# A change to a kernel

A Trainium2 kernel in Tile for eight cores. Each change is traced through the code before it is run; then its result is given, and at the end why.

## The inputs

From the reference program:

~~~python
kernel_name = 'mk_perceiver_d1_seqx_r4_888383'
~~~

The reference program's inputs, by name, type and shape, before any split over the cores:

~~~text
x: bfloat16 [8, 64, 512]
ctx_1024: bfloat16 [8, 1601, 256]
L0_xattn_Wq: bfloat16 [512, 2048]
L0_xattn_Wk: bfloat16 [256, 2048]
L0_xattn_Wv: bfloat16 [256, 2048]
L0_xattn_Wo: bfloat16 [2048, 512]
L0_xattn_gq: bfloat16 [128]
L0_xattn_gk: bfloat16 [128]
L0_attn_w_attn: bfloat16 [512, 1536]
L0_attn_b_attn: bfloat16 [1536]
L0_attn_w_proj: bfloat16 [512, 512]
L0_attn_b_proj: bfloat16 [512]
L0_ffn_w_gate_up: bfloat16 [4096, 512]
L0_ffn_w_proj: bfloat16 [512, 2048]
~~~

## The kernel

This version passes the check below.

~~~python
import concourse.bass as bass
import concourse.tile as tile
from concourse import mybir
from concourse.masks import make_identity
F32 = mybir.dt.float32
BF = mybir.dt.bfloat16
AF = mybir.ActivationFunctionType
ALU = mybir.AluOpType
AX = mybir.AxisListType
ALL = ("core_a", "core_b", "hbm")
NT = 13
NTOK = 1601
NG = 4
RLAST = NTOK - 12 * 128
def input_shard_spec():
    return {
        "x": (ALL, None, None),
        "ctx_1024": (ALL, None, None),
        "L0_ffn_w_gate_up": (ALL, None),
        "L0_ffn_w_proj": (None, ALL),
    }
def rows(t):
    return 128 if t < NT - 1 else RLAST
def kernel(tc, ins, outs):
    nc = tc.nc
    V, S, P, T, SY = nc.vector, nc.scalar, nc.gpsimd, nc.tensor, nc.sync
    out = outs[0]
    x, ctx = ins["x"], ins["ctx_1024"]
    S.preload_act_table_set("natural_log_exp_and_others")
    with tc.sbuf_pool(name="w", bufs=1) as w, tc.sbuf_pool(name="rot", bufs=2) as rot:
        early_cm = tc.sbuf_pool(name="early", bufs=1)
        early = early_cm.__enter__()
        ct = w.tile([128, NT, 256], BF, name="ct")
        wk = w.tile([128, 2, 2048], BF, name="wk")
        wq = early.tile([128, 4, 2048], BF, name="wq")
        wv = w.tile([128, 2, 2048], BF, name="wv")
        wo = w.tile([128, 16, 512], BF, name="wo")
        wa = w.tile([128, 4, 1536], BF, name="wa")
        wpa = w.tile([128, 4, 512], BF, name="wpa")
        wraw = early.tile([128, 3072], BF, name="wraw")
        xin = w.tile([128, 256], BF, name="xin")
        prow = w.tile([10, 128], BF, name="prow")
        bvB = w.tile([128, 256], BF, name="bvB")
        bpB = w.tile([128, 256], BF, name="bpB")
        wk_src = ins["L0_xattn_Wk"][:, :].rearrange("(k p) n -> p k n", p=128)
        wq_src = ins["L0_xattn_Wq"][:, :].rearrange("(k p) n -> p k n", p=128)
        def ld_wk(g):
            SY.dma_start(out=wk[:, :, g * 512:g * 512 + 512], in_=wk_src[:, :, g * 512:g * 512 + 512])
        def ld_wq(g):
            SY.dma_start(out=wq[:, :, g * 512:g * 512 + 512], in_=wq_src[:, :, g * 512:g * 512 + 512])
        def ld_ct(a, b):
            SY.dma_start(out=ct[:, a:b, :], in_=ctx[0, a * 128:b * 128, :].rearrange("(t p) c -> p t c", p=128))
        ld_ct(0, 4)
        ld_wk(0)
        for hf in range(2):
            S.dma_start(out=xin[hf * 64:hf * 64 + 64, :], in_=x[0, :, hf * 256:hf * 256 + 256])
        S.dma_start(out=prow[0:8, :], in_=ins["L0_attn_b_attn"][0:1024].rearrange("(r f) -> r f", f=128))
        S.dma_start(out=prow[8:9, :], in_=ins["L0_xattn_gq"][:].unsqueeze(0))
        S.dma_start(out=prow[9:10, :], in_=ins["L0_xattn_gk"][:].unsqueeze(0))
        ld_ct(4, 8)
        ld_ct(8, 12)
        SY.dma_start(out=ct[0:RLAST, 12, :], in_=ctx[0, 1536:1601, :])
        ld_wq(0)
        ld_wk(1)
        SY.dma_start(out=wraw[:, 0:2048].rearrange("p (r n) -> p r n", r=4), in_=ins["L0_ffn_w_gate_up"][:, :].rearrange("(r p) n -> p r n", p=128))
        SY.dma_start(out=wraw[:, 2048:3072].rearrange("p (r n) -> p r n", r=4), in_=ins["L0_ffn_w_proj"][:, :].rearrange("(r p) n -> p r n", p=128))
        ld_wq(1)
        ld_wk(2)
        ld_wq(2)
        ld_wk(3)
        ld_wq(3)
        SY.dma_start(out=wv[:], in_=ins["L0_xattn_Wv"][:, :].rearrange("(k p) n -> p k n", p=128))
        SY.dma_start(out=wo[:], in_=ins["L0_xattn_Wo"][:, :].rearrange("(k p) n -> p k n", p=128))
        SY.dma_start(out=wa[:], in_=ins["L0_attn_w_attn"][:, :].rearrange("(k p) n -> p k n", p=128))
        SY.dma_start(out=wpa[:], in_=ins["L0_attn_w_proj"][:, :].rearrange("(k p) n -> p k n", p=128))
        for hf in range(2):
            SY.dma_start(out=bvB[hf * 64:hf * 64 + 64, :], in_=ins["L0_attn_b_attn"][1024 + hf * 256:1280 + hf * 256].unsqueeze(0).broadcast_to([64, 256]))
            SY.dma_start(out=bpB[hf * 64:hf * 64 + 64, :], in_=ins["L0_attn_b_proj"][hf * 256:hf * 256 + 256].unsqueeze(0).broadcast_to([64, 256]))
        ident = w.tile([128, 128], BF, name="ident")
        identf = w.tile([128, 128], F32, name="identf")
        ones = w.tile([128, 128], BF, name="ones")
        pair = w.tile([128, 128], F32, name="pair")
        mask = w.tile([128, 64], F32, name="mask")
        eps5 = w.tile([128, 1], F32, name="eps5")
        epsf = w.tile([128, 1], F32, name="epsf")
        V.memset(ones[:], 1.0)
        V.memset(eps5[:], 1e-5)
        V.memset(epsf[:], 1.1920929e-07)
        make_identity(nc, identf[:])
        P.tensor_copy(ident[:], identf[:])
        V.tensor_scalar(pair[:, 0:64], identf[:, 0:64], 0.5, None, ALU.mult)
        V.scalar_tensor_tensor(pair[:, 0:64], identf[:, 64:128], 0.5, pair[:, 0:64], ALU.mult, ALU.add)
        V.tensor_copy(pair[:, 64:128], pair[:, 0:64])
        P.memset(mask[:], 0.0)
        for hf in range(2):
            P.affine_select(out=mask[hf * 64:hf * 64 + 64, :], in_=mask[hf * 64:hf * 64 + 64, :], compare_op=ALU.is_ge, fill=-1e30, base=0, pattern=[[-1, 64]], channel_multiplier=1)
        ctT = w.tile([128, 2, NT * 128], BF, name="ctT")
        pcol = w.tile([128, 10], F32, name="pcol")
        gvec = w.tile([128, 1], F32, name="gvec")
        X = w.tile([128, 256], F32, name="X")
        qT = w.tile([128, 16, 64], BF, name="qT")
        OT = w.tile([128, 16, 64], BF, name="OT")
        SH = w.tile([128, 3072], BF, name="SH")
        def layernorm_T(pool, src, tag):
            st = w.tile([128, 6], F32, name="st" + tag)
            mv = w.tile([128, 2], F32, name="mv" + tag)
            tot = w.tile([128, 3], F32, name="tot" + tag)
            xn = w.tile([128, 256], BF, name="xn" + tag)
            xT = w.tile([128, 2, 128], BF, name="xT" + tag)
            V.bn_stats(st[:], src)
            V.bn_aggr(mv[:], st[:])
            V.scalar_tensor_tensor(mv[:, 1:2], mv[:, 0:1], mv[:, 0:1], mv[:, 1:2], ALU.mult, ALU.add)
            ps = pool.tile([128, 2], F32, name="lnps" + tag, tag="K")
            T.matmul(ps[:], pair[:], mv[:], start=True, stop=True)
            V.tensor_copy(tot[:, 0:2], ps[:])
            V.tensor_tensor(tot[:, 2:3], tot[:, 0:1], tot[:, 0:1], ALU.mult)
            V.tensor_tensor(tot[:, 2:3], tot[:, 1:2], tot[:, 2:3], ALU.subtract)
            S.activation(tot[:, 2:3], tot[:, 2:3], AF.Ln, bias=eps5[:])
            S.activation(tot[:, 2:3], tot[:, 2:3], AF.Exp, scale=-0.5)
            V.tensor_scalar(xn[:], src, tot[:, 0:1], tot[:, 2:3], ALU.subtract, ALU.mult)
            pt = pool.tile([128, 2, 128], BF, name="lnpt" + tag, tag="K")
            for j in range(2):
                T.transpose(pt[:, j, :], xn[:, j * 128:j * 128 + 128], ident[:])
            V.tensor_copy(xT[:], pt[:])
            return xT
        with tc.psum_pool(name="pA", bufs=1) as pA, tc.manual_schedule(engines={mybir.EngineType.PE, mybir.EngineType.Activation, mybir.EngineType.DVE}):
            class KP:
                @staticmethod
                def tile(shape, dt, name, tag="K"):
                    return pA.tile(shape, dt, name=name, tag=tag, bufs=3)
            ss = pA.tile([128, NG, NT, 4], F32, name="ss")
            px = pA.tile([128, 256], F32, name="px")
            V.memset(ss[:], 1.0)
            V.tensor_copy(X[:], xin[:])
            def ctx_T(b):
                n = 4 if b < 3 else 1
                pt = KP.tile([128, 2, 512], BF, name="ctp")
                for t in range(n):
                    tt = b * 4 + t
                    for c in range(2):
                        T.transpose(pt[:, c, t * 128:t * 128 + rows(tt)], ct[0:rows(tt), tt, c * 128:c * 128 + 128], ident[0:rows(tt), 0:rows(tt)])
                ncol = 512 if b < 3 else RLAST
                V.tensor_copy(ctT[:, :, b * 512:b * 512 + ncol], pt[:, :, 0:ncol])
            NS = NG * 3
            kTs, kSs, kTt, kSt, prs, rks = {}, {}, {}, {}, {}, {}
            Ut, acc = {}, {}
            def gc(s):
                return s // 3, s % 3
            def k_unit(s, hh):
                g, c = gc(s)
                h = g * 4 + hh
                if hh == 0:
                    kTs[s] = rot.tile([128, 4, 512], BF, name="kT", bufs=3)
                    kSs[s] = rot.tile([128, 4, 512], BF, name="kS", bufs=2)
                ps = KP.tile([128, 512], F32, name="kps")
                for kt in range(2):
                    T.matmul(ps[:], wk[:, kt, h * 128:h * 128 + 128], ctT[:, kt, c * 512:c * 512 + 512], start=kt == 0, stop=kt == 1)
                S.activation(kSs[s][:, hh, :], ps[:], AF.Square)
                V.tensor_copy(kTs[s][:, hh, :], ps[:])
            def k_tail(g):
                kTt[g] = rot.tile([128, 4, RLAST], BF, name="kTt", bufs=2)
                kSt[g] = rot.tile([128, 4, RLAST], BF, name="kSt", bufs=2)
                ps = KP.tile([128, 4, RLAST], F32, name="kps4")
                for hh in range(4):
                    h = g * 4 + hh
                    for kt in range(2):
                        T.matmul(ps[:, hh, :], wk[:, kt, h * 128:h * 128 + 128], ctT[:, kt, 1536:NTOK], start=kt == 0, stop=kt == 1)
                S.activation(kSt[g][:], ps[:], AF.Square)
                V.tensor_copy(kTt[g][:], ps[:])
            def tiles(s):
                g, c = gc(s)
                return list(range(c * 4, c * 4 + (5 if c == 2 else 4)))
            def kslice(main, tail, s, t, hh):
                g, c = gc(s)
                if t == 12:
                    return tail[g][:, hh, :]
                return main[s][:, hh, (t % 4) * 128:(t % 4) * 128 + 128]
            def sumsq(s):
                g, c = gc(s)
                for t in tiles(s):
                    for hh in range(4):
                        T.matmul(ss[0:rows(t), g, t, hh:hh + 1], kslice(kSs, kSt, s, t, hh), ones[:, 0:1], start=True, stop=True)
            def rk_act(s):
                g, c = gc(s)
                n = len(tiles(s))
                rks[s] = rot.tile([128, 5, 4], F32, name="rk", bufs=3)
                S.activation(rks[s][:, 0:n], ss[:, g, c * 4:c * 4 + n], AF.Ln, bias=eps5[:], scale=1.0 / 128)
                S.activation(rks[s][:, 0:n], rks[s][:, 0:n], AF.Exp, scale=-0.5)
            sps = {}
            def score(s, j):
                g, c = gc(s)
                ts = [12] if j == 2 else [c * 4 + j * 2, c * 4 + j * 2 + 1]
                n, r = len(ts), rows(ts[0])
                if j == 0:
                    prs[s] = rot.tile([128, 5, 256], BF, name="pr", bufs=4)
                sc = pA.tile([128, 2, 4, 64], F32, name="sc", tag="sc", bufs=2)
                for u, t in enumerate(ts):
                    for hh in range(4):
                        T.matmul(sc[0:r, u, hh, :], kslice(kTs, kTt, s, t, hh), qT[:, g * 4 + hh, :], start=True, stop=True)
                sp = rot.tile([128, 2, 4, 64], F32, name="sp", bufs=3)
                V.tensor_tensor(sp[0:r, 0:n].rearrange("p u h q -> p (u h) q"), sc[0:r, 0:n].rearrange("p u h q -> p (u h) q"),
                                rks[s][0:r, j * 2:j * 2 + n, :].rearrange("p u h -> p (u h)").unsqueeze(2).broadcast_to([r, n * 4, 64]), ALU.mult)
                sps[s, j] = (sp, n, r)
            def expo(s, j):
                sp, n, r = sps[s, j]
                S.activation(prs[s][0:r, j * 2:j * 2 + n, :], sp[0:r, 0:n].rearrange("p u h q -> p u (h q)"), AF.Exp)
            def dens(s):
                g, c = gc(s)
                pr = prs[s]
                if c == 0:
                    acc[g] = rot.tile([128, 2, 256], F32, name="acc", bufs=2)
                    P.tensor_tensor(acc[g][:], pr[:, 0:2, :], pr[:, 2:4, :], ALU.add)
                else:
                    P.tensor_tensor(acc[g][:], acc[g][:], pr[:, 0:2, :], ALU.add)
                    P.tensor_tensor(acc[g][:], acc[g][:], pr[:, 2:4, :], ALU.add)
                if c == 2:
                    P.tensor_tensor(acc[g][0:RLAST, 0, :], acc[g][0:RLAST, 0, :], pr[0:RLAST, 4, :], ALU.add)
            def umm(s, j0, j1):
                g, c = gc(s)
                if c == 0 and j0 == 0:
                    Ut[g] = pA.tile([128, 2, 256], F32, name="U", tag="U", bufs=1)
                for j in range(j0, min(j1, len(tiles(s)))):
                    t = tiles(s)[j]
                    r = rows(t)
                    for c2 in range(2):
                        T.matmul(Ut[g][:, c2, :], ct[0:r, t, c2 * 128:c2 * 128 + 128], prs[s][0:r, j, :], start=t == 0 and c2 == 0, stop=t == NT - 1, skip_group_check=True)
            Usd, rbd = {}, {}
            def fin_a(g):
                Us = Usd[g] = rot.tile([128, 2, 256], BF, name="Us")
                V.tensor_copy(Us[:], Ut[g][:])
                ab = rot.tile([128, 256], BF, name="ab")
                P.tensor_tensor(ab[:], acc[g][:, 0, :], acc[g][:, 1, :], ALU.add)
                rb = KP.tile([128, 256], F32, name="rb")
                T.matmul(rb[:], ones[:], ab[:], start=True, stop=True)
                rbs = rbd[g] = rot.tile([128, 256], F32, name="rbs")
                S.activation(rbs[:], rb[:], AF.Ln)
                S.activation(rbs[:], rbs[:], AF.Exp, scale=-1.0)
            def fin_b(g):
                po = KP.tile([128, 4, 64], F32, name="po")
                for hh in range(4):
                    h = g * 4 + hh
                    for c in range(2):
                        T.matmul(po[:, hh, :], wv[:, c, h * 128:h * 128 + 128], Usd[g][:, c, hh * 64:hh * 64 + 64], start=c == 0, stop=c == 1)
                V.tensor_tensor(OT[:, g * 4:g * 4 + 4, :].rearrange("p h q -> p (h q)"), po[:].rearrange("p h q -> p (h q)"), rbd[g][:], ALU.mult)
            def fin_c(g):
                for hh in range(4):
                    h = g * 4 + hh
                    for hf in range(2):
                        T.matmul(px[hf * 64:hf * 64 + 64, :], OT[:, h, :], wo[:, h, hf * 256:hf * 256 + 256], start=h == 0, stop=h == 15)
            qd = {}
            def q_a(g):
                pq = KP.tile([128, 256], F32, name="pq")
                for hh in range(4):
                    h = g * 4 + hh
                    for kt in range(4):
                        T.matmul(pq[:, hh * 64:hh * 64 + 64], wq[:, kt, h * 128:h * 128 + 128], xT1[:, kt % 2, (kt // 2) * 64:(kt // 2) * 64 + 64], start=kt == 0, stop=kt == 3)
                qs = rot.tile([128, 256], BF, name="qs")
                qr = rot.tile([128, 256], F32, name="qr")
                S.activation(qs[:], pq[:], AF.Square)
                V.tensor_scalar(qr[:], pq[:], gvec[:], None, ALU.mult)
                qd[g] = (qs, qr)
            def q_b(g):
                qs, qr = qd[g]
                p2 = KP.tile([128, 256], F32, name="p2")
                T.matmul(p2[:], ones[:], qs[:], start=True, stop=True)
                lq = rot.tile([128, 256], F32, name="lq")
                S.activation(lq[:], p2[:], AF.Ln, bias=eps5[:], scale=1.0 / 128)
                S.activation(lq[:], lq[:], AF.Exp, scale=-0.5)
                V.tensor_tensor(qT[:, g * 4:g * 4 + 4, :].rearrange("p h q -> p (h q)"), qr[:], lq[:], ALU.mult)
            wr3 = wraw[:].rearrange("p (g e) -> p g e", e=64)
            sm = w.tile([128, 48], F32, name="sm")
            scb = w.tile([128, 48], BF, name="scb")
            rsc = w.tile([128, 48], F32, name="rsc")
            tq = early.tile([128, 3072], BF, name="tq")
            t2q = early.tile([128, 3072], BF, name="t2q")
            tq3 = tq[:].rearrange("p (g e) -> p g e", e=64)
            def quant_a(i):
                gs = slice(i * 12, i * 12 + 12)
                V.tensor_reduce(sm[:, gs], wr3[:, gs, :], AX.X, ALU.add, apply_absolute_value=True)
                if i == 3:
                    V.tensor_scalar(scb[:], sm[:], 1.0 / 64, 1e-8, ALU.mult, ALU.max)
                    V.reciprocal(rsc[:], scb[:])
                    for k in range(4):
                        ks = slice(k * 12, k * 12 + 12)
                        P.tensor_tensor(tq3[:, ks, :], wr3[:, ks, :], rsc[:, ks].unsqueeze(2).broadcast_to([128, 12, 64]), ALU.mult)
            def quant_b(i):
                cs = slice(i * 768, i * 768 + 768)
                ks = slice(i * 12, i * 12 + 12)
                V.tensor_scalar(t2q[:, cs], tq[:, cs], -0.5, -1.0, ALU.is_lt, ALU.mult)
                V.tensor_scalar(tq[:, cs], tq[:, cs], 0.5, None, ALU.is_gt)
                V.tensor_tensor(tq[:, cs], tq[:, cs], t2q[:, cs], ALU.add)
                P.tensor_tensor(tq3[:, ks, :], tq3[:, ks, :], scb[:, ks].unsqueeze(2).broadcast_to([128, 12, 64]), ALU.mult)
            def quant_T(b):
                pt = KP.tile([128, 8, 128], BF, name="wtp")
                for i in range(8):
                    if b < 2:
                        kt, rt = b * 2 + i // 4, i % 4
                        src = tq[:, rt * 512 + kt * 128:rt * 512 + kt * 128 + 128]
                    else:
                        ht, dt = i // 4, i % 4
                        src = tq[:, 2048 + dt * 256 + ht * 128:2048 + dt * 256 + ht * 128 + 128]
                    T.transpose(pt[:, i, :], src, ident[:])
                V.tensor_copy(SH[:, b * 1024:b * 1024 + 1024], pt[:].rearrange("p i q -> p (i q)"))
            extra = {}
            def at(s, slot, fn, *a):
                extra.setdefault((s, slot), []).append((fn, a))
            def run(s, slot):
                for fn, a in extra.get((s, slot), ()):
                    fn(*a)
            xT1 = None
            for s in range(NS + 2):
                g, c = gc(s)
                if s < NS and s < 3:
                    if s == 0:
                        ctx_T(0)
                    ctx_next = s + 1
                if s < NS:
                    k_unit(s, 0)
                    if s == 0:
                        pp = KP.tile([128, 10], BF, name="pp")
                        T.transpose(pp[:], prow[:], ident[0:10, 0:10])
                        V.tensor_copy(pcol[:], pp[:])
                        V.scalar_tensor_tensor(gvec[:], pcol[:, 8:9], 128.0 ** -0.5, pcol[:, 9:10], ALU.mult, ALU.mult)
                if 0 <= s - 1 < NS:
                    sumsq(s - 1)
                if s < NS:
                    k_unit(s, 1)
                run(s, 1)
                if 0 <= s - 1 < NS:
                    rk_act(s - 1)
                    score(s - 1, 0)
                if 0 <= s - 2 < NS:
                    umm(s - 2, 0, 2)
                if s < NS:
                    k_unit(s, 2)
                    if s == 0:
                        xT1 = layernorm_T(KP, X[:], "1")
                run(s, 2)
                if 0 <= s - 1 < NS:
                    expo(s - 1, 0)
                    score(s - 1, 1)
                if 0 <= s - 2 < NS:
                    umm(s - 2, 2, 5)
                if s < NS:
                    k_unit(s, 3)
                    if s < 3:
                        ctx_T(s + 1)
                    if c == 2:
                        k_tail(g)
                if 0 <= s - 1 < NS:
                    expo(s - 1, 1)
                    if (s - 1) % 3 == 2:
                        score(s - 1, 2)
                        expo(s - 1, 2)
                    dens(s - 1)
                if s == 0:
                    q_a(0)
                    q_b(0)
                if s < NS and c == 1 and g + 1 < NG:
                    q_a(g + 1)
                if s < NS and c == 2 and g + 1 < NG:
                    q_b(g + 1)
                if s - 2 >= 0 and (s - 2) % 3 == 2:
                    gg = (s - 2) // 3
                    fin_a(gg)
                    if gg < NG - 1:
                        at(s + 1, 1, fin_b, gg)
                        at(s + 1, 2, fin_c, gg)
                    else:
                        fin_b(gg)
                        fin_c(gg)
                if s in (1, 2):
                    quant_a(2 * (s - 1))
                    quant_a(2 * (s - 1) + 1)
                if s in (4, 5):
                    quant_b(2 * (s - 4))
                    quant_b(2 * (s - 4) + 1)
                if s == 7:
                    for b in range(3):
                        quant_T(b)
                    early_cm.__exit__(None, None, None)
                    late_cm = tc.sbuf_pool(name="late", bufs=1, reuse_waits="tile")
                    late = late_cm.__enter__()
                    G = late.tile([128, 8, 3072], BF, name="G")
                    M = late.tile([128, 8, 256], BF, name="M")
                    with tc.collective(replica_groups=[list(range(8))], shared_outs=[G[:]], sems=1) as cc:
                        (rv,) = cc.sems
                        cc.remote_dma_broadcast_einops(G[:], SH[:], remote_sem=rv, repeat="R p f -> S p R f")
                        cc.wait_inc(rv, 16, acquire=[G[:]])
            x1 = w.tile([128, 256], F32, name="x1")
            V.tensor_tensor(x1[:], X[:], px[:], ALU.add)
        with tc.psum_pool(name="pB", bufs=1) as pB:
            class KB:
                @staticmethod
                def tile(shape, dt, name, tag="K"):
                    return pB.tile(shape, dt, name=name, tag=tag, bufs=4)
            xT2 = layernorm_T(KB, x1[:], "2")
            x1b = w.tile([128, 256], F32, name="x1b")
            V.tensor_tensor(x1b[:], x1[:], bpB[:], ALU.add)
            def xs(xT, kt):
                return xT[:, kt % 2, (kt // 2) * 64:(kt // 2) * 64 + 64]
            pqk = KB.tile([128, 8, 64], F32, name="pqk")
            for c in range(8):
                for kt in range(4):
                    T.matmul(pqk[:, c, :], wa[:, kt, c * 128:c * 128 + 128], xs(xT2, kt), start=kt == 0, stop=kt == 3)
            qk = w.tile([128, 8, 64], BF, name="qk")
            V.tensor_tensor(qk[:], pqk[:], pcol[:, 0:8].unsqueeze(2).broadcast_to([128, 8, 64]), ALU.add)
            pv = KB.tile([128, 256], F32, name="pv")
            for kt in range(4):
                for hf in range(2):
                    T.matmul(pv[hf * 64:hf * 64 + 64, :], xs(xT2, kt), wa[:, kt, 1024 + hf * 256:1280 + hf * 256], start=kt == 0, stop=kt == 3)
            vs = w.tile([128, 256], BF, name="vs")
            V.tensor_tensor(vs[:], pv[:], bvB[:], ALU.add)
            pS = [pB.tile([128, 2, 64], F32, name="pS%d" % i) for i in range(4)]
            for c in range(4):
                for i in range(4):
                    par, cc2 = c % 2, c // 2
                    T.matmul(pS[i][par * 64:par * 64 + 64, cc2, :], qk[32 * i:32 * i + 32, c, :], qk[32 * i:32 * i + 32, 4 + c, :], start=True, stop=True)
            sm2 = w.tile([128, 4, 2, 64], F32, name="sm2")
            mx = w.tile([128, 8], F32, name="mx")
            for i in range(4):
                V.tensor_tensor(sm2[:, i], pS[i][:], mask[:].unsqueeze(1).broadcast_to([128, 2, 64]), ALU.add)
            s3 = sm2[:].rearrange("p i c k -> p (i c) k")
            V.tensor_reduce(mx[:], s3, AX.X, ALU.max)
            V.tensor_tensor(s3, s3, mx[:].unsqueeze(2).broadcast_to([128, 8, 64]), ALU.subtract)
            S.activation(s3, s3, AF.Exp, scale=32.0 ** -0.5)
            V.tensor_reduce(mx[:], s3, AX.X, ALU.add)
            V.reciprocal(mx[:], mx[:])
            pn = w.tile([128, 4, 128], BF, name="pn")
            V.tensor_tensor(pn[:].rearrange("p i (c k) -> p (i c) k", c=2), s3, mx[:].unsqueeze(2).broadcast_to([128, 8, 64]), ALU.mult)
            pT = KB.tile([128, 4, 128], BF, name="pT")
            for i in range(4):
                T.transpose(pT[:, i, :], pn[:, i, :], ident[:])
            PT = w.tile([128, 4, 128], BF, name="PT")
            V.tensor_copy(PT[:], pT[:])
            AT = w.tile([128, 2, 2, 64], BF, name="AT")
            pO = [KB.tile([128, 2, 64], F32, name="pO%d" % i) for i in range(2)]
            for par in range(2):
                for cc2 in range(2):
                    for i in range(4):
                        h = 4 * (2 * cc2 + par) + i
                        T.matmul(pO[cc2][32 * i:32 * i + 32, par, :], vs[cc2 * 64:cc2 * 64 + 64, (h % 8) * 32:(h % 8) * 32 + 32], PT[cc2 * 64:cc2 * 64 + 64, i, par * 64:par * 64 + 64], start=True, stop=True)
            for cc2 in range(2):
                V.tensor_copy(AT[:, cc2], pO[cc2][:])
            py = KB.tile([128, 256], F32, name="py")
            for c in range(4):
                for hf in range(2):
                    T.matmul(py[hf * 64:hf * 64 + 64, :], AT[:, c // 2, c % 2, :], wpa[:, c, hf * 256:hf * 256 + 256], start=c == 0, stop=c == 3)
            x2 = w.tile([128, 256], F32, name="x2")
            V.tensor_tensor(x2[:], x1b[:], py[:], ALU.add)
            xT3 = layernorm_T(KB, x2[:], "3")
        with tc.psum_pool(name="pC", bufs=1) as pC:
            py2 = pC.tile([128, 256], F32, name="py2")
            pz = pC.tile([128, 1], F32, name="pz")
            hb = w.tile([128, 16, 64], BF, name="hb")
            hq = w.tile([128, 16, 64], BF, name="hq")
            for b in range(2):
                pg = pC.tile([128, 8, 64], F32, name="pg", tag="pg", bufs=2)
                pu = pC.tile([128, 8, 64], F32, name="pu", tag="pu", bufs=2)
                for dst, base in ((pg, 0), (pu, 4)):
                    for cc2 in range(8):
                        c = b * 8 + cc2
                        slot, off = base + c // 4, (c % 4) * 128
                        for kt in range(4):
                            T.matmul(dst[:, cc2, :], G[:, slot, kt * 512 + off:kt * 512 + off + 128], xs(xT3, kt), start=kt == 0, stop=kt == 3)
                e = rot.tile([128, 8, 64], F32, name="e", tag="tmpf")
                S.activation(e[:], pg[:], AF.Silu)
                V.tensor_tensor(hb[:, b * 8:b * 8 + 8, :], e[:], pu[:], ALU.mult)
                S.activation(hq[:, b * 8:b * 8 + 8, :], hb[:, b * 8:b * 8 + 8, :], AF.Square)
            for c in range(16):
                for hf in range(2):
                    T.matmul(py2[hf * 64:hf * 64 + 64, :], hb[:, c, :], G[:, c // 2, 2048 + (c % 2) * 512 + hf * 256:2048 + (c % 2) * 512 + hf * 256 + 256], start=c == 0, stop=c == 15)
            for c in range(16):
                for hf in range(2):
                    T.matmul(pz[hf * 64:hf * 64 + 64, :], hq[:, c, :], ones[:, 0:1], start=c == 0, stop=c == 15)
            iv = w.tile([128, 1], F32, name="iv")
            S.activation(iv[:], pz[:], AF.Ln, bias=epsf[:], scale=1.0 / 2048)
            S.activation(iv[:], iv[:], AF.Exp, scale=-0.5)
            fin = w.tile([128, 256], BF, name="fin")
            V.scalar_tensor_tensor(fin[:], py2[:], iv[:], x2[:], ALU.mult, ALU.add)
            with tc.collective(replica_groups=[list(range(8))], shared_outs=[M[:]], sems=1) as cc:
                (rv,) = cc.sems
                cc.remote_dma_broadcast_einops(M[:], fin[:], remote_sem=rv, repeat="R p f -> S p R f")
                cc.wait_inc(rv, 16, acquire=[M[:]])
            SY.dma_start(out=out[:, :, 0:256].rearrange("r q f -> q r f"), in_=M[0:64])
            S.dma_start(out=out[:, :, 256:512].rearrange("r q f -> q r f"), in_=M[64:128])
        late_cm.__exit__(None, None, None)
~~~

## The check

Each version is built for the chip and then run in the instruction-level simulator with its race detector on. The run must end, and the outputs must be finite and agree with the reference within bounds. A version can fail by a data race, a semaphore race, a deadlock, NaN or inf, wrong values, a read of memory that it has not written, or a refusal by the build. The simulator fills memory that was never written with NaN and refuses most reads of bytes that still belong to an earlier tile. Tile gives a tile its slot at its first write; tiles of one tag take their slots in the order in which the code first writes them, while other ready work may be reordered; a deadlock over slots is found when the kernel is built.

## Change 1, to the kernel above

~~~diff
--- before.py
+++ after.py
@@ -50,10 +50,10 @@
             SY.dma_start(out=wq[:, :, g * 512:g * 512 + 512], in_=wq_src[:, :, g * 512:g * 512 + 512])
         def ld_ct(a, b):
             SY.dma_start(out=ct[:, a:b, :], in_=ctx[0, a * 128:b * 128, :].rearrange("(t p) c -> p t c", p=128))
+        for hf in range(2):
+            S.dma_start(out=xin[hf * 64:hf * 64 + 64, :], in_=x[0, :, hf * 256:hf * 256 + 256])
         ld_ct(0, 4)
         ld_wk(0)
-        for hf in range(2):
-            S.dma_start(out=xin[hf * 64:hf * 64 + 64, :], in_=x[0, :, hf * 256:hf * 256 + 256])
         S.dma_start(out=prow[0:8, :], in_=ins["L0_attn_b_attn"][0:1024].rearrange("(r f) -> r f", f=128))
         S.dma_start(out=prow[8:9, :], in_=ins["L0_xattn_gq"][:].unsqueeze(0))
         S.dma_start(out=prow[9:10, :], in_=ins["L0_xattn_gk"][:].unsqueeze(0))
@@ -97,41 +97,49 @@
         ctT = w.tile([128, 2, NT * 128], BF, name="ctT")
         pcol = w.tile([128, 10], F32, name="pcol")
         gvec = w.tile([128, 1], F32, name="gvec")
-        X = w.tile([128, 256], F32, name="X")
+        X = xin
         qT = w.tile([128, 16, 64], BF, name="qT")
         OT = w.tile([128, 16, 64], BF, name="OT")
         SH = w.tile([128, 3072], BF, name="SH")
-        def layernorm_T(pool, src, tag):
+        def ln_stats(pool, src, tag):
             st = w.tile([128, 6], F32, name="st" + tag)
             mv = w.tile([128, 2], F32, name="mv" + tag)
-            tot = w.tile([128, 3], F32, name="tot" + tag)
-            xn = w.tile([128, 256], BF, name="xn" + tag)
-            xT = w.tile([128, 2, 128], BF, name="xT" + tag)
+            rs = w.tile([128, 2], F32, name="rs" + tag)
             V.bn_stats(st[:], src)
             V.bn_aggr(mv[:], st[:])
             V.scalar_tensor_tensor(mv[:, 1:2], mv[:, 0:1], mv[:, 0:1], mv[:, 1:2], ALU.mult, ALU.add)
-            ps = pool.tile([128, 2], F32, name="lnps" + tag, tag="K")
+            ps = pool.tile([128, 2], F32, name="lnps" + tag)
             T.matmul(ps[:], pair[:], mv[:], start=True, stop=True)
-            V.tensor_copy(tot[:, 0:2], ps[:])
-            V.tensor_tensor(tot[:, 2:3], tot[:, 0:1], tot[:, 0:1], ALU.mult)
-            V.tensor_tensor(tot[:, 2:3], tot[:, 1:2], tot[:, 2:3], ALU.subtract)
-            S.activation(tot[:, 2:3], tot[:, 2:3], AF.Ln, bias=eps5[:])
-            S.activation(tot[:, 2:3], tot[:, 2:3], AF.Exp, scale=-0.5)
-            V.tensor_scalar(xn[:], src, tot[:, 0:1], tot[:, 2:3], ALU.subtract, ALU.mult)
-            pt = pool.tile([128, 2, 128], BF, name="lnpt" + tag, tag="K")
+            V.scalar_tensor_tensor(rs[:, 0:1], ps[:, 0:1], ps[:, 0:1], eps5[:], ALU.mult, ALU.subtract, reverse1=True)
+            S.activation(rs[:, 1:2], ps[:, 1:2], AF.Ln, bias=rs[:, 0:1])
+            S.activation(rs[:, 1:2], rs[:, 1:2], AF.Exp, scale=-0.5)
+            return ps[:, 0:1], rs[:, 1:2]
+        def ln_apply(pool, src, mean, rstd, tag):
+            xn = w.tile([128, 256], BF, name="xn" + tag)
+            xT = w.tile([128, 2, 128], BF, name="xT" + tag)
+            V.tensor_scalar(xn[:], src, mean, rstd, ALU.subtract, ALU.mult)
+            pt = pool.tile([128, 2, 128], BF, name="lnpt" + tag)
             for j in range(2):
                 T.transpose(pt[:, j, :], xn[:, j * 128:j * 128 + 128], ident[:])
             V.tensor_copy(xT[:], pt[:])
             return xT
+        def layernorm_T(pool, src, tag):
+            mean, rstd = ln_stats(pool, src, tag)
+            return ln_apply(pool, src, mean, rstd, tag)
         with tc.psum_pool(name="pA", bufs=1) as pA, tc.manual_schedule(engines={mybir.EngineType.PE, mybir.EngineType.Activation, mybir.EngineType.DVE}):
             class KP:
                 @staticmethod
                 def tile(shape, dt, name, tag="K"):
                     return pA.tile(shape, dt, name=name, tag=tag, bufs=3)
             ss = pA.tile([128, NG, NT, 4], F32, name="ss")
-            px = pA.tile([128, 256], F32, name="px")
             V.memset(ss[:], 1.0)
-            V.tensor_copy(X[:], xin[:])
+            class MP:
+                @staticmethod
+                def tile(shape, dt, name, tag="M"):
+                    return pA.tile(shape, dt, name=name, tag="M", bufs=1)
+            wup = KP.tile([128, 128], F32, name="wup")
+            for _ in range(14):
+                T.matmul(wup[:], ones[:], ones[:], start=True, stop=True)
             def ctx_T(b):
                 n = 4 if b < 3 else 1
                 pt = KP.tile([128, 2, 512], BF, name="ctp")
@@ -151,12 +159,16 @@
                 h = g * 4 + hh
                 if hh == 0:
                     kTs[s] = rot.tile([128, 4, 512], BF, name="kT", bufs=3)
-                    kSs[s] = rot.tile([128, 4, 512], BF, name="kS", bufs=2)
+                    kSs[s] = rot.tile([128, 4, 512], BF, name="kS", bufs=3)
                 ps = KP.tile([128, 512], F32, name="kps")
                 for kt in range(2):
                     T.matmul(ps[:], wk[:, kt, h * 128:h * 128 + 128], ctT[:, kt, c * 512:c * 512 + 512], start=kt == 0, stop=kt == 1)
-                S.activation(kSs[s][:, hh, :], ps[:], AF.Square)
-                V.tensor_copy(kTs[s][:, hh, :], ps[:])
+                if hh == 1:
+                    S.copy(kTs[s][:, hh, :], ps[:])
+                    P.tensor_tensor(kSs[s][:, hh, :], kTs[s][:, hh, :], kTs[s][:, hh, :], ALU.mult)
+                else:
+                    S.activation(kSs[s][:, hh, :], ps[:], AF.Square)
+                    V.tensor_copy(kTs[s][:, hh, :], ps[:])
             def k_tail(g):
                 kTt[g] = rot.tile([128, 4, RLAST], BF, name="kTt", bufs=2)
                 kSt[g] = rot.tile([128, 4, RLAST], BF, name="kSt", bufs=2)
@@ -224,32 +236,38 @@
                     r = rows(t)
                     for c2 in range(2):
                         T.matmul(Ut[g][:, c2, :], ct[0:r, t, c2 * 128:c2 * 128 + 128], prs[s][0:r, j, :], start=t == 0 and c2 == 0, stop=t == NT - 1, skip_group_check=True)
-            Usd, rbd = {}, {}
-            def fin_a(g):
+            Usd, rbd, abd = {}, {}, {}
+            def fold(g):
+                ab = abd[g] = rot.tile([128, 256], BF, name="ab")
+                P.tensor_tensor(ab[:], acc[g][:, 0, :], acc[g][:, 1, :], ALU.add)
+            def fin_u(g):
                 Us = Usd[g] = rot.tile([128, 2, 256], BF, name="Us")
                 V.tensor_copy(Us[:], Ut[g][:])
-                ab = rot.tile([128, 256], BF, name="ab")
-                P.tensor_tensor(ab[:], acc[g][:, 0, :], acc[g][:, 1, :], ALU.add)
-                rb = KP.tile([128, 256], F32, name="rb")
-                T.matmul(rb[:], ones[:], ab[:], start=True, stop=True)
+            def fin_den(g, extra_s=None):
+                rb = MP.tile([128, 256], F32, name="rb")
+                T.matmul(rb[:], ones[:], abd[g][:], start=True, stop=extra_s is None)
+                if extra_s is not None:
+                    n = len(tiles(extra_s))
+                    for j, t in enumerate(tiles(extra_s)):
+                        T.matmul(rb[:], ones[0:rows(t), :], prs[extra_s][0:rows(t), j, :], start=False, stop=j == n - 1)
                 rbs = rbd[g] = rot.tile([128, 256], F32, name="rbs")
                 S.activation(rbs[:], rb[:], AF.Ln)
                 S.activation(rbs[:], rbs[:], AF.Exp, scale=-1.0)
-            def fin_b(g):
-                po = KP.tile([128, 4, 64], F32, name="po")
+            def fin_o(g, pool=MP):
+                po = pool.tile([128, 4, 64], F32, name="po")
                 for hh in range(4):
                     h = g * 4 + hh
                     for c in range(2):
                         T.matmul(po[:, hh, :], wv[:, c, h * 128:h * 128 + 128], Usd[g][:, c, hh * 64:hh * 64 + 64], start=c == 0, stop=c == 1)
                 V.tensor_tensor(OT[:, g * 4:g * 4 + 4, :].rearrange("p h q -> p (h q)"), po[:].rearrange("p h q -> p (h q)"), rbd[g][:], ALU.mult)
-            def fin_c(g):
+            def fin_x(g):
                 for hh in range(4):
                     h = g * 4 + hh
                     for hf in range(2):
                         T.matmul(px[hf * 64:hf * 64 + 64, :], OT[:, h, :], wo[:, h, hf * 256:hf * 256 + 256], start=h == 0, stop=h == 15)
             qd = {}
             def q_a(g):
-                pq = KP.tile([128, 256], F32, name="pq")
+                pq = MP.tile([128, 256], F32, name="pq")
                 for hh in range(4):
                     h = g * 4 + hh
                     for kt in range(4):
@@ -261,7 +279,7 @@
                 qd[g] = (qs, qr)
             def q_b(g):
                 qs, qr = qd[g]
-                p2 = KP.tile([128, 256], F32, name="p2")
+                p2 = MP.tile([128, 256], F32, name="p2")
                 T.matmul(p2[:], ones[:], qs[:], start=True, stop=True)
                 lq = rot.tile([128, 256], F32, name="lq")
                 S.activation(lq[:], p2[:], AF.Ln, bias=eps5[:], scale=1.0 / 128)
@@ -291,7 +309,7 @@
                 V.tensor_tensor(tq[:, cs], tq[:, cs], t2q[:, cs], ALU.add)
                 P.tensor_tensor(tq3[:, ks, :], tq3[:, ks, :], scb[:, ks].unsqueeze(2).broadcast_to([128, 12, 64]), ALU.mult)
             def quant_T(b):
-                pt = KP.tile([128, 8, 128], BF, name="wtp")
+                pt = MP.tile([128, 8, 128], BF, name="wtp")
                 for i in range(8):
                     if b < 2:
                         kt, rt = b * 2 + i // 4, i % 4
@@ -301,81 +319,82 @@
                         src = tq[:, 2048 + dt * 256 + ht * 128:2048 + dt * 256 + ht * 128 + 128]
                     T.transpose(pt[:, i, :], src, ident[:])
                 V.tensor_copy(SH[:, b * 1024:b * 1024 + 1024], pt[:].rearrange("p i q -> p (i q)"))
-            extra = {}
-            def at(s, slot, fn, *a):
-                extra.setdefault((s, slot), []).append((fn, a))
-            def run(s, slot):
-                for fn, a in extra.get((s, slot), ()):
-                    fn(*a)
-            xT1 = None
+            ctx_T(0)
+            mean1, rstd1 = ln_stats(MP, X[:], "1")
+            px = None
             for s in range(NS + 2):
                 g, c = gc(s)
-                if s < NS and s < 3:
-                    if s == 0:
-                        ctx_T(0)
-                    ctx_next = s + 1
-                if s < NS:
+                live, sl, su = s < NS, 0 <= s - 1 < NS, 0 <= s - 2 < NS
+                if live:
                     k_unit(s, 0)
-                    if s == 0:
-                        pp = KP.tile([128, 10], BF, name="pp")
-                        T.transpose(pp[:], prow[:], ident[0:10, 0:10])
-                        V.tensor_copy(pcol[:], pp[:])
-                        V.scalar_tensor_tensor(gvec[:], pcol[:, 8:9], 128.0 ** -0.5, pcol[:, 9:10], ALU.mult, ALU.mult)
-                if 0 <= s - 1 < NS:
+                if sl:
                     sumsq(s - 1)
-                if s < NS:
+                if s == 0:
+                    xT1 = ln_apply(MP, X[:], mean1, rstd1, "1")
+                if live and c == 1 and g + 1 < NG:
+                    q_a(g + 1)
+                gf = (s - 5) // 3
+                if live and c == 2 and gf >= 0:
+                    fin_den(gf)
+                if live:
                     k_unit(s, 1)
-                run(s, 1)
-                if 0 <= s - 1 < NS:
+                if sl:
                     rk_act(s - 1)
                     score(s - 1, 0)
-                if 0 <= s - 2 < NS:
+                if su:
                     umm(s - 2, 0, 2)
-                if s < NS:
+                if live:
                     k_unit(s, 2)
-                    if s == 0:
-                        xT1 = layernorm_T(KP, X[:], "1")
-                run(s, 2)
-                if 0 <= s - 1 < NS:
+                if s == 0:
+                    pp = MP.tile([128, 10], BF, name="pp")
+                    T.transpose(pp[:], prow[:], ident[0:10, 0:10])
+                    V.tensor_copy(pcol[:], pp[:])
+                    V.scalar_tensor_tensor(gvec[:], pcol[:, 8:9], 128.0 ** -0.5, pcol[:, 9:10], ALU.mult, ALU.mult)
+                    ctx_T(1)
+                    q_a(0)
+                if live and c == 1 and g + 1 < NG:
+                    q_b(g + 1)
+                if live and c == 2 and gf >= 0:
+                    fin_o(gf)
+                if sl:
                     expo(s - 1, 0)
                     score(s - 1, 1)
-                if 0 <= s - 2 < NS:
+                if su:
                     umm(s - 2, 2, 5)
-                if s < NS:
+                if live:
                     k_unit(s, 3)
-                    if s < 3:
-                        ctx_T(s + 1)
                     if c == 2:
                         k_tail(g)
-                if 0 <= s - 1 < NS:
+                if s == 0:
+                    q_b(0)
+                if s in (1, 2):
+                    ctx_T(s + 1)
+                if sl:
                     expo(s - 1, 1)
                     if (s - 1) % 3 == 2:
                         score(s - 1, 2)
                         expo(s - 1, 2)
-                    dens(s - 1)
-                if s == 0:
-                    q_a(0)
-                    q_b(0)
-                if s < NS and c == 1 and g + 1 < NG:
-                    q_a(g + 1)
-                if s < NS and c == 2 and g + 1 < NG:
-                    q_b(g + 1)
-                if s - 2 >= 0 and (s - 2) % 3 == 2:
-                    gg = (s - 2) // 3
-                    fin_a(gg)
-                    if gg < NG - 1:
-                        at(s + 1, 1, fin_b, gg)
-                        at(s + 1, 2, fin_c, gg)
-                    else:
-                        fin_b(gg)
-                        fin_c(gg)
+                    if s - 1 < NS - 1:
+                        dens(s - 1)
+                        if (s - 1) % 3 == 2 or s - 1 == NS - 2:
+                            fold((s - 1) // 3)
+                if su and (s - 2) % 3 == 2:
+                    fin_u((s - 2) // 3)
+                if s == NS:
+                    px = KP.tile([128, 256], F32, name="px")
+                    for gg in range(NG - 1):
+                        fin_x(gg)
+                    fin_den(NG - 1, NS - 1)
+                if s == NS + 1:
+                    fin_o(NG - 1)
+                    fin_x(NG - 1)
                 if s in (1, 2):
                     quant_a(2 * (s - 1))
                     quant_a(2 * (s - 1) + 1)
                 if s in (4, 5):
                     quant_b(2 * (s - 4))
                     quant_b(2 * (s - 4) + 1)
-                if s == 7:
+                if s == 6:
                     for b in range(3):
                         quant_T(b)
                     early_cm.__exit__(None, None, None)
~~~

### Trace

1. The diff, in order.
 - The `xin` loads move ahead of `ld_ct(0, 4)` on the Activation queue.
 - `X = xin`: the residual becomes the bf16 tile, with no fp32 copy.
 - `layernorm_T` splits into `ln_stats` and `ln_apply`; the mean stays in PSUM as `ps[:, 0:1]`.
 - `px` loses its own bank. A pool tag `M` with `bufs=1` is added, and a `wup` tile in tag `K` takes 14 matmuls.
 - `kS` goes to `bufs=3`; for `hh == 1` the copy goes to ScalarE and the square to GpSimd.
 - `fin_a/b/c` become `fold`, `fin_u`, `fin_den`, `fin_o`, `fin_x`.
 - `pq`, `p2`, `wtp`, `pp` move to tag `M`.
 - The main loop is reordered: `ctx_T`, `q_a`, `q_b`, the finishing steps, and the pool exit with its collective moves from `s == 7` to `s == 6`.

2. `X = xin`. Is every read of X preceded by a write? Both 64-partition halves are loaded by the two DMAs. `bn_stats` and `V.tensor_tensor(x1[:], X[:], px[:], ALU.add)` read bf16 from SBUF, and the old X was an exact copy of the same values. This closes.

3. Layernorm. `V.scalar_tensor_tensor(rs[:, 0:1], ps[:, 0:1], ps[:, 0:1], eps5[:], ALU.mult, ALU.subtract, reverse1=True)` gives eps − mean². The Ln then takes E[x²] + eps − mean², the old quantity. Are there two PSUM inputs? One tensor is in PSUM (`ps`), `eps5` is in SBUF, and the other `ps` is a pointer scalar; the Trainium skill's PSUM page limits VectorE to one PSUM tensor input and does not count pointer scalars. Both scalars of the later `tensor_scalar` are fp32. The operands close.

4. PSUM banks. `ss` is 832 bytes, so 1; `M` 1; `K` 3; `sc` is 2 × 2048 bytes, so 2; `U` 1. The total is 8 of 8. `px` takes a `K` slot at `s == 12`, after which no `live` unit asks for `K`, so it keeps that slot until `x1`.

5. Tag `M` with one slot. Sequence: lnps1, lnpt1, pp, pq, p2 (s=0); pq, p2 (s=1); pq, p2 (s=4); rb, po (s=5); wtp ×3 (s=6); pq, p2 (s=7); rb, po (s=8); rb, po (s=11); rb (s=12); po (s=13). Does a reader sit behind a later writer? lnps1's last reader is the `xn` line, which precedes the lnpt1 transposes that need `xn`. Each `pq` is read inside `q_a`, before `p2` is written. No cycle is found.

6. GpSimd square. `P.tensor_tensor(kSs[s][:, hh, :], kTs[s][:, hh, :], ...)` has SBUF operands only, and ScalarE writes `kTs[s][:, 1, :]` on the line before. `kSs[s]` with three slots waits for sumsq(s−3), issued at trip s−2. This is legal and ordered.

7. Finishing steps. Group 0: `fold(0)` at s=3, `fin_u(0)` at s=4, `fin_den(0)` and `fin_o(0)` at s=5. Group 2: 9, 10, 11. Group 3: dens(9) and dens(10), `fold(3)` at s=11, then `fin_den(3, 11)` adds tiles 8 to 12 from `prs[11]`, with the last tile cut to 65 rows. The denominator is complete. `umm(11)` and `fin_u(3)` come at s=13 before `fin_o(3)`. `fin_x` runs h = 0..11, then 12..15, so start and stop fall rightly.

8. `ctx_T` placement. Which trip writes each column range of `ctT`? `ctx_T(0)` before the loop gives 0–511. `ctx_T(1)` at s=0 gives 512–1023, and s=1 reads it. `ctx_T(2)` at s=1 gives 1024–1535, and s=2 reads it. `ctx_T(3)` comes from `if s in (1, 2): ctx_T(s + 1)` at s=2 and gives 1536–1600.
 Who reads 1536–1600 first? `k_tail` does: `ctT[:, kt, 1536:NTOK]`. It is called under `if c == 2:`, with c = 2 first at s=2, directly after `k_unit(s, 3)`. In the new text that call stands above `if s in (1, 2): ctx_T(s + 1)`.
 The old text had `if s < 3: ctx_T(s + 1)` above `if c == 2: k_tail(g)`. So at s=2, `k_tail(0)` is traced before any write of these columns. Tile derives dependencies from accesses already traced, so the later transpose copy becomes a write after this read. PE is also under manual order, so the matmuls stay ahead of `ctx_T(3)`'s transposes.
 `ctT` is a `bufs=1` tile of pool `w`, and no line memsets it. The first tail matmuls therefore read 65 columns never written, which the simulator holds as NaN, on every schedule. This is a failure.

9. Exit of pool `early` at `s == 6`. Which tiles live there? `wq`, `wraw`, `tq`, `t2q`. The quant work ends at s=5 and `quant_T` runs just before the exit, so those three close.
 `wq` is read by `q_a(g + 1)` where c == 1: s=1, 4 and 7. At s=7, g=2, so `q_a(3)` reads `wq[:, kt, h * 128:...]` for h = 12..15.
 In the old code the exit came at the end of trip 7, after that call. Now it comes a trip earlier, and `late` opens with `G` (8 × 3072 × 2 = 49152 bytes per partition), filled by the remote broadcast, on space the early pool gave back. `q_a(3)` thus reads a tile whose pool has closed: a second stale read, also certain from the text.

10. Other places. `wup` is written and never read; `ones` is memset before it. `pp` and `gvec` are computed before `q_a(0)`. `q_b(0)` at the end of trip 0 precedes score(0, 0) at s=1.

11. Weighing. Two faults stand on every schedule. The earlier in the stream is `k_tail(0)` reading `ctT` columns 1536–1600 before `ctx_T(3)` writes them. The later is `q_a(3)` reading `wq` after the early pool is closed. Both are reads of bytes that do not hold the tile's data. A NaN report is the nearest alternative name; a build refusal of the closed tile is another. The forecast is a failure by an unwritten or stale read.

Verdict before the run: it reads memory that it has not written, or goes out of bounds (chance of passing: 2 in 100).

### Result

The version read memory that it had not written, or went out of bounds.

~~~text
concourse.bass_interp.WorkerFailure: Worker process crashed during simulation: 1 (exit code 1), 2 (exit code 1), 3 (exit code 1), 4 (exit code 1), 5 (exit code 1), 6 (exit code 1), 7 (exit code 1), 8 (exit code 1)
Worker 1 raised RuntimeError: Attempt to read data for sbuf tensor ctT_168 (id: 25) accessed memory that's uninitialized
(The other workers' errors are in this exception's `raised`, and on stderr.)
~~~

## Trying a fix

Step 8 found this fault: the message names `ctT_168`, the tile whose columns 1536 to 1600 `k_tail(0)` reads too early, on all eight workers. `ctx_T(3)` must precede that call. The early exit of step 9 is mended too, since `q_a(3)` still needs `wq` at `s == 7`.

~~~diff
--- before.py
+++ after.py
@@ -364,10 +364,10 @@
                 if live:
                     k_unit(s, 3)
+                    if s in (1, 2):
+                        ctx_T(s + 1)
                     if c == 2:
                         k_tail(g)
                 if s == 0:
                     q_b(0)
-                if s in (1, 2):
-                    ctx_T(s + 1)
                 if sl:
                     expo(s - 1, 1)
@@ -398,4 +398,5 @@
                     for b in range(3):
                         quant_T(b)
+                if s == 7:
                     early_cm.__exit__(None, None, None)
                     late_cm = tc.sbuf_pool(name="late", bufs=1, reuse_waits="tile")
~~~

At trip 2 the tail columns are now written before `k_tail(0)` reads them, and `wq` stays open until `q_a(3)` has been traced. `quant_T` stays at trip 6. The moved `ctx_T` tile is released by its copy before `k_tail` asks for a `K` slot. Space does not grow, whereas moving `wq` into `w` would add 16384 bytes per partition. The remaining risk is a fault in the split denominator that the first read hid. Chance of passing: 86 in 100.

The patched version passed the check.

The run confirms that with `ctx_T(3)` above `k_tail(0)` the check passes; the patched version was not run on a chip. The first hunk cures the fault. The second, not tested alone, orders more than shown to be needed and gives up the exit and broadcast at trip 6, so "mended too" is unproven. "on all eight workers" is too wide: eight crashed, but the printed `ctT_168` line is Worker 1's.

## Why change 1 failed

Dependencies follow the order in which accesses are traced: a read written before its producer gets no dependency on it, and only the producer waits for the read. In the original kernel, `ctx_T(s + 1)` above `k_tail(g)` gave that protection. A chip would be harmed too (not run): keys of tokens 1536 to 1600 for heads 0 to 3 would come from leftover SBUF bytes.

The trace in hindsight. The forecast was right, and step 8 decided it.

Step 9, "a second stale read, also certain from the text", was not shown, and the first run stopped at `ctT`. The space "the early pool gave back" may be reused by `G`, but reuse alone does not make the read stale: `G` would also have to be written before `q_a(3)` has read `wq`. A tile's release depends on all its accesses, and the step did not show that this one was left out. The patched version does not test the point, since it moves the exit to `s == 7`.

Step 11, "Two faults stand on every schedule", therefore claims too much: one was shown, the `ctT` read. The passing run also settles, for the check, the doubt named before it: the split denominator.

To carry over. When a reordering splits a producer call from a consumer it used to precede, list for each column range the trip and line that write it and the first line that reads it, tail pieces included.
